# A change to a kernel

A Trainium2 kernel in Tile. Each change is traced through the code before it is run; then its result is given, and at the end why.

## The inputs

From the reference program:

~~~python
kernel_name = 'mk_seq_postln_d1_jaxref_r4_a0e41a'
_drawn_inputs = setup_inputs
def setup_inputs(seed: int=0):
    np.random.seed(seed)
    _w = jnp.asarray
    def _L0_attn_setup():
        import jax, jax.numpy as jnp
        import numpy as np
        D_MODEL, D_STATE, D_CONV, EXPAND = (256, 16, 4, 2)
        D_INNER = EXPAND * D_MODEL
        BATCH, SEQ = (2, 1024)
        key = jax.random.key(seed)
        ks = jax.random.split(key, 6)
        s = 0.02
        return {'input_tensor': jax.random.normal(ks[0], (BATCH, SEQ, D_MODEL), jnp.float32), 'W_in': jax.random.normal(ks[1], (D_MODEL, 2 * D_INNER), jnp.float32) * s, 'conv_w': jax.random.normal(ks[2], (D_INNER, 1, D_CONV), jnp.float32) * s, 'conv_b': jnp.zeros((D_INNER,), jnp.float32), 'W_x': jax.random.normal(ks[3], (D_INNER, 2 * D_STATE + 1), jnp.float32) * s, 'A_log': jnp.log(jnp.arange(1, D_STATE + 1, dtype=jnp.float32)), 'D_param': jnp.ones((D_INNER,), jnp.float32), 'W_out': jax.random.normal(ks[4], (D_INNER, D_MODEL), jnp.float32) * s}
    _L0_attn_in = _L0_attn_setup()
    def _L0_ffn_setup():
        import jax, jax.numpy as jnp
        import numpy as np
        D_MODEL, D_FF, N_EXP = (256, 1024, 8)
        key = jax.random.key(seed)
        ks = jax.random.split(key, 8)
        s = lambda fan_in: 1.0 / np.sqrt(fan_in)
        x = jax.random.normal(ks[0], (4, 512, D_MODEL), dtype=jnp.float32)
        Wr = jax.random.uniform(ks[1], (N_EXP, D_MODEL), jnp.float32, -s(D_MODEL), s(D_MODEL))
        br = jax.random.uniform(ks[2], (N_EXP,), jnp.float32, -s(D_MODEL), s(D_MODEL))
        W1 = jax.random.uniform(ks[3], (N_EXP, D_FF, D_MODEL), jnp.float32, -s(D_MODEL), s(D_MODEL))
        b1 = jax.random.uniform(ks[4], (N_EXP, D_FF), jnp.float32, -s(D_MODEL), s(D_MODEL))
        W2 = jax.random.uniform(ks[5], (N_EXP, D_MODEL, D_FF), jnp.float32, -s(D_FF), s(D_FF))
        b2 = jax.random.uniform(ks[6], (N_EXP, D_MODEL), jnp.float32, -s(D_FF), s(D_FF))
        return {'x': x, 'Wr': Wr, 'br': br, 'W1': W1, 'b1': b1, 'W2': W2, 'b2': b2}
    _L0_ffn_in = _L0_ffn_setup()
    _d = {'L0_attn_input_tensor': _L0_attn_in['input_tensor'], 'L0_attn_W_in': _L0_attn_in['W_in'], 'L0_attn_conv_w': _L0_attn_in['conv_w'], 'L0_attn_conv_b': _L0_attn_in['conv_b'], 'L0_attn_W_x': _L0_attn_in['W_x'], 'L0_attn_A_log': _L0_attn_in['A_log'], 'L0_attn_D_param': _L0_attn_in['D_param'], 'L0_attn_W_out': _L0_attn_in['W_out'], 'L0_ffn_Wr': _L0_ffn_in['Wr'], 'L0_ffn_br': _L0_ffn_in['br'], 'L0_ffn_W1': _L0_ffn_in['W1'], 'L0_ffn_b1': _L0_ffn_in['b1'], 'L0_ffn_W2': _L0_ffn_in['W2'], 'L0_ffn_b2': _L0_ffn_in['b2']}
    _x0 = _d['L0_attn_input_tensor']
    _d['L0_attn_input_tensor'] = jax.random.normal(jax.random.fold_in(jax.random.key(seed), 1), (1, 4096, 256), dtype=_x0.dtype)
    del _x0
    return _d
def setup_inputs(seed=0):
    import zlib
    import numpy as np
    out = dict(_drawn_inputs(seed))
    spreads = {'L0_attn_conv_b': (0.0, 0.354), 'L0_attn_D_param': (1.0, 0.6)}
    factors = {'L0_attn_W_in': 3.15,
     'L0_attn_conv_w': 8.0,
     'L0_attn_W_x': 8.0,
     'L0_attn_A_log': 8.0,
     'L0_attn_W_out': 2.937,
     'L0_ffn_b1': 4.035,
     'L0_ffn_b2': 3.17}
    for name, (base, spread) in spreads.items():
        noise = np.random.default_rng([zlib.crc32(name.encode()), seed]).standard_normal(out[name].shape)
        drawn = base * np.exp(spread * noise) if base else spread * noise
        out[name] = jnp.asarray(drawn.astype(out[name].dtype))
    for name, factor in factors.items():
        out[name] = (out[name] * factor).astype(out[name].dtype)
    return out
~~~

## The kernel

This version passes the check below. Parts that the changes do not touch are left out, as marked.

~~~python
from contextlib import ExitStack
import concourse.bass as bass
import concourse.tile as tile
from concourse import mybir
from concourse._compat import with_exitstack
from concourse.masks import make_identity
F32 = mybir.dt.float32
I32 = mybir.dt.int32
BF16 = mybir.dt.bfloat16
AF = mybir.ActivationFunctionType
ALU = mybir.AluOpType
AX = mybir.AxisListType
PSUM = bass.MemoryType.PSUM
DRAM = bass.MemoryType.DRAM
P = 128
T, D = 4096, 256
DI, NS, KC = 512, 16, 4
NE, FF = 8, 1024
TB = 512
NB = T // TB
JT = TB // P
NT = T // P
DC = D // P
CC = DI // P
FC = FF // P
NSB = (T + NE * (P - 1)) // P
EARLY = {n: -(-(n * TB - NE * (P - 1)) // P) for n in (3, 5, 6)}
SURE = 32
WARM = 12
AHEAD = 2
SLOTS = 3
RUN = -(-(SURE - EARLY[6]) // SLOTS)
ROOM = (8, 8, 8, 48, 48)
EXTRA, LESS, MORE = len(ROOM), min(ROOM), max(ROOM)
LONG = {EARLY[6] + SLOTS * n: n for n in range(EXTRA)}
assert EXTRA <= RUN and sorted(ROOM) == list(ROOM)
SELDOM = SURE - 4
EPS = 1e-5
Q, H = 32, 64
OFF = 2 * NE * T
XW = 2 * NS + 1
NM = NE + 1
LROWS = NE * T // P + 1
O2 = DC * FF
OB = O2 + FC * D
OC = OB + FC
WROW = OC + D
RD, RB, RC = 0, 32, 64
NR = RC + NS
ROUND = """
    project.0:0 gauge:1 gate:2 project.1:0 tokens_of:4 taps.0:0 gauge_out:1 taps.1:0
    project.2:0 project.3:0 taps.2:0 project_out.0:2 taps.3:0 rank:3 project_out.1:2
    project_out.2:2 blocks_of:3 look_weights:0 project.4:0 project.5:0 look_out:1
    project.6:0 scan:1 project_out.3:2 choose:2 look:0 project.7:0
"""
ROUNDS = 12
QUARTERS = {
    7: "030001202020010100010001000",
    8: "001000000010110110000000021",
    9: "100001011000101000000001001",
    10: "000000000000110000110000222",
    11: "000100000000000000000000000",
}
LOG_SERIES = (0.33333338, 0.19999444, 0.14308298, 0.1071537, 0.1214478)
@with_exitstack
# ... lines 66 to 82 left out
):
    nc = tc.nc
    ctx.enter_context(tc.manual_schedule(engines={mybir.EngineType.PE}))
    const = ctx.enter_context(tc.tile_pool(name="const", bufs=1))
    dram = ctx.enter_context(tc.tile_pool(name="dram", bufs=1, space=DRAM))
    ps = ctx.enter_context(tc.tile_pool(name="ps", bufs=3, space=PSUM))
    a2 = ctx.enter_context(tc.tile_pool(name="a2", bufs=2))
    a3 = ctx.enter_context(tc.tile_pool(name="a3", bufs=3))
    def bank(tag, name, bufs=None):
        return ps.tile([P, 512], F32, tag=tag, name=name, bufs=bufs)
    x1d = dram.tile([T + 1, D], F32, name="x1d")
    lists = dram.tile([LROWS * P, 1], I32, name="lists")
    st = {}
    def load(i):
        xTb = a2.tile([P, DC, TB], F32, tag="xTb", name=f"xTb{i}")
        at = slice(i * TB, (i + 1) * TB)
        if i:
            nc.sync.dma_start(xTb, xT[:, at].rearrange("(c p) t -> p c t", p=P))
        xb = a2.tile([P, JT, D + NM], F32, tag="xb", name=f"xb{i}")
        st[i] = {"xTb": xTb, "xb": xb}
    def load_rows(i):
        nc.sync.dma_start(
            st[i]["xb"][:, :, 0:D], x[i * TB : (i + 1) * TB, :].rearrange("(j p) d -> p j d", p=P)
        )
    load(0)
    win = const.tile([P, DC, 2 * DI], F32, name="win")
    first = TB // 2
    def columns(at):
        nc.sync.dma_start(win[:, :, at], W_in[:, at].rearrange("(c p) n -> p c n", p=P))
    for at in (slice(0, first), slice(first, TB)):
# ... lines 113 to 118 left out
    cw = const.tile([P, CC, KC], F32, name="cw")
    nc.scalar.dma_start(cw, conv_w.rearrange("(c p) k -> p c k", p=P))
    cb = const.tile([P, CC], F32, name="cb")
    nc.scalar.dma_start(cb, conv_b)
    columns(slice(DI, 2 * DI))
    wr = const.tile([P, DC, Q], F32, name="wr")
# ... lines 125 to 127 left out
    wx = const.tile([P, CC, H], F32, name="wx")
    nc.vector.memset(wx, 0.0)
    al = const.tile([NS, 1], F32, name="al")
    dp = const.tile([P, CC], F32, name="dp")
    wout = const.tile([P, CC, D + NM], F32, name="wout")
    brb = const.tile([P, NE], F32, name="brb")
    nega = const.tile([NS, 1], F32, name="nega")
    def load_later():
        nc.sync.dma_start(wx[:, :, 0:XW], W_x.rearrange("(c p) n -> p c n", p=P))
        nc.sync.dma_start(al, A_log)
        nc.sync.dma_start(dp, D_param)
        nc.sync.dma_start(woutT, W_outT.rearrange("(c p) n -> p c n", p=P))
        nc.sync.dma_start(wout[:, :, 0:D], W_out.rearrange("(c p) d -> p c d", p=P))
        nc.sync.dma_start(brb, br.to_broadcast([P, NE]))
        nc.sync.dma_start(x1d[T : T + 1, :], parts_[P - 1 : P, 0:D])
        nc.sync.dma_start(lists.rearrange("(p n) one -> p (n one)", p=P), noone)
    eps = const.tile([P, 1], F32, name="eps")
    nc.gpsimd.memset(eps, EPS)
    ident = const.tile([P, P], F32, name="ident")
    make_identity(nc, ident)
    ones = const.tile([P, P], F32, name="ones")
    nc.gpsimd.memset(ones, 1.0)
    idle = bank("tr", "idle", 2)
    for n in range(WARM):
        nc.tensor.transpose(idle[:, n % 4 * P : (n % 4 + 1) * P], ident, ident)
    def iota(shape, pattern, base, channel, name, dtype=F32):
        t = const.tile(shape, dtype, name=name)
        nc.gpsimd.iota(
            t, pattern=pattern, base=base, channel_multiplier=channel,
            allow_small_or_imprecise_dtypes=True,
        )
        return t
    back = iota([P, NE], [[-1, NE]], NE, 0, "back")
    part = iota([P, 1], [[0, 1]], 0, 1, "part")
    blockno = iota([P, NSB], [[P, NSB]], 0, 0, "blockno")
    blockoff = iota([P, NSB], [[P, NSB]], OFF, 0, "blockoff")
    tokenno = iota([P, NT], [[P, NT]], 0, 1, "tokenno", I32)
    noone = iota([P, LROWS], [[0, LROWS]], T, 0, "noone", I32)
    oneb = const.tile([P, P], BF16, name="oneb")
    nc.vector.tensor_copy(oneb, ones)
    trib = const.tile([P, P], BF16, name="trib")
    nc.gpsimd.affine_select(
        trib, oneb, pattern=[[1, P]], compare_op=ALU.is_gt, fill=0.0, base=0,
        channel_multiplier=-1,
    )
    sr = const.tile([P, JT, NR], F32, name="sr")
    nc.gpsimd.memset(sr, 0.0)
    parts_ = const.tile([P, TB], F32, name="parts_")
    nc.gpsimd.memset(parts_, 0.0)
    ones8 = const.tile([P, NE], F32, name="ones8")
    nc.gpsimd.memset(ones8, 1.0)
    earlier = const.tile([P, NB + 1, NE], BF16, name="earlier")
# ... lines 180 to 183 left out
    def layernorm(pool, rows, done, name):
        n = rows.shape[0]
        st = pool.tile([P, 6], F32, tag="st", name=f"st{name}")[0:n, :]
        nc.vector.bn_stats(st, rows)
        mv = pool.tile([P, 2], F32, tag="mv", name=f"mv{name}")[0:n, :]
        nc.vector.bn_aggr(mv, st)
        sd = pool.tile([P, 1], F32, tag="sd", name=f"sd{name}")[0:n, :]
        nc.scalar.activation(sd, mv[:, 1:2], AF.Sqrt, bias=eps[0:n, :])
        nc.vector.reciprocal(sd, sd)
        nc.vector.tensor_scalar(done, rows, mv[:, 0:1], sd, ALU.subtract, ALU.mult)
    index, weights, further = {}, {}, {}
    taken = iota([P, NE], [[T, NE]], 0, 0, "taken")
    held = []
    spare = const.tile([1, NSB - SURE], I32, name="spare")
    expertno = iota([P, NE], [[1, NE]], 0, 0, "expertno")
    r1 = ctx.enter_context(tc.tile_pool(name="r1", bufs=1))
    def order(b0, b):
        if b0 == EARLY[6] and b < SURE - b0:
            b = b % SLOTS * RUN + b // SLOTS
        return slice(b, b + 1)
    def table(b0, nb, columns, rows, early):
        def small(tag, shape, dtype=F32):
            return r1.tile([P, *shape], dtype, tag=tag, name=f"{tag}{b0}")
        def wide(a, n=nb):
            return a.unsqueeze(1).to_broadcast([P, n, NE])
        def number(n):
            return blockno[:, 0:n].unsqueeze(2).to_broadcast([P, n, NE])
        pn = bank("tr", f"pn{b0}", 2)
        nc.tensor.matmul(
            pn[:, 0:NE], lhsT=oneb, rhs=earlier[:, columns, :], start=True, stop=True
        )
        up = small("up", [NE], I32)
        nc.vector.tensor_scalar(
            up, pn[:, 0:NE], 0.0 if early else float(P - 1), None, ALU.add
        )
        nc.vector.tensor_scalar(up, up, -P, None, ALU.bitwise_and)
        whole = small("whole", [NE])
        nc.vector.tensor_tensor(whole, up, taken, ALU.subtract)
        longer = 0 if early else EXTRA
        if longer:
            def down(tag, rows):
                t = small(tag, [NE], I32)
                nc.vector.tensor_scalar(t, pn[:, 0:NE], float(P - 1 - rows), None, ALU.add)
                nc.vector.tensor_scalar(t, t, -P, None, ALU.bitwise_and)
                return t
# ... lines 229 to 272 left out
            )
            used = small("used", [longer])
            nc.vector.tensor_reduce(used, mine, AX.X, ALU.add)
            nc.vector.scalar_tensor_tensor(
                blockno[:, 0:longer], used, -float(OFF), blockno[:, 0:longer], ALU.mult, ALU.add
            )
            nc.vector.tensor_scalar(key, low, -float(P + OFF), None, ALU.add)
            nc.vector.tensor_tensor(key, key, at, ALU.subtract)
            nc.vector.tensor_tensor(mine, mine, wide(key, longer), ALU.mult)
            row_of = small("row_of", [longer])
            nc.vector.tensor_reduce(row_of, mine, AX.X, ALU.add)
        ends = small("ends", [NE])
        nc.vector.tensor_tensor_scan(ends, ones8, whole, 0.0, ALU.mult, ALU.add)
        starts = small("starts", [NE])
        nc.vector.tensor_tensor(starts, ends, whole, ALU.subtract)
        if not early:
            total = const.tile([1, 1], I32, name="total")
# ... lines 290 to 294 left out
        if longer:
            nc.vector.tensor_scalar(shift, shift, base[:, 2:3], None, ALU.subtract)
        past = small("past", [nb, NE])
        nc.vector.tensor_tensor(past, wide(ends), number(nb), ALU.is_le)
        here = small("here", [nb, NE])
        nc.vector.tensor_tensor(here, wide(starts), number(nb), ALU.is_le)
        nc.vector.tensor_tensor(here, here, past, ALU.subtract)
        nc.vector.tensor_tensor(here, here, wide(shift), ALU.mult)
        row = small("row", [nb + longer])
        nc.vector.tensor_reduce(row[:, 0:nb], here, AX.X, ALU.add)
        if longer:
            nc.vector.tensor_tensor(row[:, 0:longer], row[:, 0:longer], row_of, ALU.add)
            nc.vector.tensor_scalar(
                row[:, longer:nb], row[:, longer:nb], base[:, 0:1], None, ALU.subtract
            )
            nc.vector.scalar_tensor_tensor(
                row[:, nb:], row_of, float(P), blockoff[:, 0:longer], ALU.add, ALU.add
            )
        nc.vector.tensor_tensor(row[:, 0:nb], row[:, 0:nb], blockoff[:, 0:nb], ALU.add)
        n = nb + longer
        own = small("own", [n])[0:n, :]
        nc.vector.tensor_tensor(own, row[0:n, :], ident[0:n, 0:n], ALU.mult)
        line = small("line", [1])[0:n, :]
        nc.vector.tensor_reduce(line, own, AX.X, ALU.add)
        lineno = small("lineno", [1], I32)[0:n, :]
        nc.vector.tensor_scalar(lineno, line, 1.0 / P, float(LROWS - 1), ALU.mult, ALU.min)
        entries = small("entries", [P], I32)[0:n, :]
        nc.gpsimd.indirect_dma_start(
            out=entries, out_offset=None,
            in_=lists.rearrange("(r c) one -> r (c one)", c=P),
            in_offset=bass.IndirectOffsetOnAxis(ap=lineno, axis=0),
        )
        eb = small("eb", [nb])
        nc.vector.tensor_reduce(eb, past, AX.X, ALU.add)
        if longer:
            nc.vector.tensor_tensor(eb[:, 0:longer], eb[:, 0:longer], expert_of, ALU.add)
        nc.vector.tensor_scalar(eb, eb, float(P), None, ALU.mult)
        if not early:
            nc.vector.tensor_scalar(
                spare, eb[0:1, SURE - b0 : NSB - b0], float((NE - 1) * P), None, ALU.min
# ... lines 335 to 340 left out
        widx = const.tile([P, nb], I32, name=f"widx{b0}")
        nc.vector.tensor_scalar(widx, eb, part, None, ALU.add)
        for b in range(min(nb, SURE - b0)):
            weights[b0 + b] = widx[:, order(b0, b)]
        if early:
            left = small("left", [NE])
            nc.vector.tensor_scalar(left, starts, -1.0, float(nb * P), ALU.mult, ALU.add)
            nc.vector.scalar_tensor_tensor(left, left, 0.0, whole, ALU.max, ALU.min)
            nc.vector.tensor_tensor(taken, taken, left, ALU.add)
        def lookup():
            pi = bank("tr", f"pi{b0}", 2)
            numbers = small("numbers", [P])[0:n, :]
            nc.vector.tensor_copy(numbers, entries)
            nc.tensor.transpose(pi[:, 0:n], numbers, ident[0:n, 0:n])
            tidx = const.tile([P, n], I32, name=f"tidx{b0}")
            nc.vector.tensor_copy(tidx, pi[:, 0:n])
            for b in range(nb):
                index[b0 + b] = rows, tidx[:, order(b0, b)]
            for b, x in LONG.items() if longer else ():
                further[b] = tidx[:, nb + x : nb + x + 1]
        return lookup
    m2 = ctx.enter_context(tc.tile_pool(name="m2", bufs=2))
    m3 = ctx.enter_context(tc.tile_pool(name="m3", bufs=3))
    held_weights = [const.tile([P, WROW], F32, name=f"we{n}") for n in range(SLOTS)]
    woutT = held_weights[-1][:, 0 : DC * DI].rearrange("p (c n) -> p c n", c=DC)
    def router_weights():
        pw = bank("tr", "pw", 2)
        for dc in range(DC):
            nc.tensor.matmul(
                pw[:, 0:NE], lhsT=ones, rhs=wr[:, dc, 0:NE], start=(dc == 0), stop=(dc == DC - 1)
            )
        mean = const.tile([P, NE], F32, name="mean")
        nc.vector.tensor_scalar(mean, pw[:, 0:NE], 1.0 / D, None, ALU.mult)
        nc.vector.tensor_tensor(
            wr[:, :, 0:NE], wr[:, :, 0:NE], mean.unsqueeze(1).to_broadcast([P, DC, NE]),
            ALU.subtract,
        )
    xgs, wes, turned, hid, last, open_, ys = {}, {}, {}, {}, {}, {}, {}
    xgf, openf, yf, ends_, wide_, xss, seldom_in = {}, {}, {}, {}, {}, {}, []
    current = 0
    def gather(to, rows, at):
        nc.gpsimd.indirect_dma_start(
            out=to, out_offset=None, in_=x1d[0:rows, :],
            in_offset=bass.IndirectOffsetOnAxis(ap=at, axis=0),
        )
    def prefetch(b):
        for n in range(b, min(b + AHEAD, SURE - 1) + 1):
            if n in index and n not in xgs:
                xgs[n] = m3.tile([P, D], F32, tag="xg", name=f"xg{n}", bufs=4)
                gather(xgs[n], *index[n])
                if n in LONG:
                    ends_[n] = a2.tile([P, CC, KC - 1 + TB], F32, tag="xc", name=f"long{n}")
                    ends_[n] = ends_[n].rearrange("p c t -> p (c t)")
                    gather(ends_[n][:, 0:D], index[n][0], further[n])
                    xgf[n] = ends_[n][:, 0:D]
            if n in weights and n not in wes:
                wes[n] = held_weights[n % SLOTS]
                nc.gpsimd.indirect_dma_start(
                    out=wes[n][:, :], out_offset=None, in_=experts,
                    in_offset=bass.IndirectOffsetOnAxis(ap=weights[n], axis=0),
                    bounds_check=NE * P - 1, oob_is_err=False,
                )
    def more_of(b):
        return ROOM[LONG[b]] if b in LONG else 0
    def tile_of(b):
        return Q if more_of(b) <= Q else H
    def buffer(b):
        if b not in wide_:
            wide_[b] = a3.tile([P, CC, TB], F32, tag="sg", name=f"wide{b}")
            wide_[b] = wide_[b].rearrange("p c t -> p (c t)")
        return wide_[b]
    def seldom_rows():
        if not seldom_in:
            rows = a3.tile([P, CC, TB], F32, tag="cv", name="seldom")
            seldom_in.append(rows.rearrange("p c t -> p (c t)"))
        return seldom_in[0]
    def turn(b):
        n = P + more_of(b)
        px = bank("tr", f"pg{b}", 2)
        for dc in range(DC):
            at = slice(dc * P, (dc + 1) * P)
            nc.tensor.transpose(px[:, at], xgs[b][:, at], ident)
            if b in LONG:
                nc.tensor.transpose(px[:, D + dc * P : D + (dc + 1) * P], xgf[b][:, at], ident)
        if b in LONG:
            turned[b] = buffer(b)[:, FC * n : (FC + DC) * n]
        elif b >= SURE:
            turned[b] = seldom_rows()[:, (NSB - SURE) * D :][:, 0 : DC * P]
        else:
            turned[b] = m2.tile([P, DC * P], F32, tag="xgT", name=f"xgT{b}")
        for at, rows in ((0, P), (P, n - P)):
            if rows:
                first = DC * at
                nc.vector.tensor_copy(
                    turned[b].rearrange("p (c t) -> p c t", t=n)[:, :, at : at + rows],
                    px[:, first : first + D].rearrange("p (c t) -> p c t", t=P)[:, :, 0:rows],
                )
    def hidden(b, half):
        we, xgT, w = wes[b], turned[b], P + more_of(b)
        if half == 0:
            if b in LONG:
                hid[b] = buffer(b)[:, 0 : FC * w].rearrange("p (c t) -> p c t", t=w)
            else:
                hid[b] = m2.tile([P, FC, P], F32, tag="hT", name=f"hT{b}")
        hT = hid[b]
        per = 512 // P if b not in LONG else 2
# ... lines 447 to 465 left out
    def close(b, half):
        we, hT = wes[b], hid[b]
        if half == 0:
            open_[b] = bank("o", f"pe{b}")
        py = open_[b]
        def out_weights(fc):
            return we[:, O2 + fc * D : O2 + (fc + 1) * D]
# ... lines 473 to 479 left out
        if b in LONG:
            openf[b], n, w = bank("o", f"pf{b}"), more_of(b), tile_of(b)
            for fc in range(FC):
                g = fc * w % P
                nc.tensor.matmul(
                    openf[b][g : g + n, 0:D], lhsT=hT[:, fc, P:], rhs=out_weights(fc),
                    start=(fc < P // w), stop=(fc >= FC - P // w), tile_position=(0, g),
                )
        xss[b] = m2.tile([P, D], F32, tag="xs", name=f"xs{b}")
        with tc.issue_after(last[b].ins):
            nc.vector.tensor_tensor(xss[b], xgs[b], we[:, OC : OC + D], ALU.add)
        if b != SELDOM:
            finish(b)
    def finish(b):
        we, py, xs = wes[b], open_[b], xss[b]
        r = m2.tile([P, D], F32, tag="r", name=f"r{b}")
        nc.vector.tensor_tensor(r, py[:, 0:D], xs, ALU.add)
        ys[b] = m2.tile([P, D], F32, tag="y", name=f"y{b}")
        layernorm(m2, r, ys[b], f"m{b}")
        if b in LONG:
            m = more_of(b)
            xs, r, yf[b] = (ends_[b][0:m, n * D : (n + 1) * D] for n in (1, 2, 3))
            nc.vector.tensor_tensor(xs, xgf[b][0:m, :], we[0:m, OC : OC + D], ALU.add)
            for g in range(0, P, tile_of(b)):
                nc.vector.tensor_tensor(r, openf[b][g : g + m, 0:D], r if g else xs, ALU.add)
            layernorm(m2, r, yf[b], f"f{b}")
    def scatter(b):
        for rows, at in ((ys[b], index[b][1]), *(((yf[b], further[b][0 : more_of(b), :]),) if b in LONG else ())):
            moved = nc.gpsimd.indirect_dma_start(
                out=out, out_offset=bass.IndirectOffsetOnAxis(ap=at, axis=0),
                in_=rows, in_offset=None, bounds_check=T - 1, oob_is_err=False,
            )
            tc.declare_no_dep(moved.ins, group="rows", reason="blocks have no row in common")
            tc.add_to_no_dep_group("rows", moved.ins)
    def seldom():
        with tc.If(held[1] > (SURE - EARLY[6]) * P, preferred_fallthrough_block=False):
            with tc.For_i(0, NSB - SURE) as n:
                b = SURE
                at = seldom_rows()[:, bass.ds(n * D, D)]
                wes[b] = held_weights[SELDOM % SLOTS]
                row = nc.values_load(
                    spare[0:1, bass.ds(n, 1)], engines=[mybir.EngineType.SP],
                    min_val=0, max_val=(NE - 1) * P,
                )
                nc.sync.dma_start(wes[b], experts[bass.ds(row, P), :])
                one = m2.tile([P, D], F32, tag="y", name="seldom_x")
                nc.sync.dma_start(one, at)
# ... lines 527 to 533 left out
    def blocks():
        nonlocal current
        for b in range(SURE):
            current = b
            if b - 1 == SELDOM:
                seldom()
                finish(SELDOM)
            prefetch(b)
            if SELDOM - 6 <= b < SELDOM - 2:
                for n in range(SURE + b - SELDOM + 6, NSB, 4):
                    gather(seldom_rows()[:, (n - SURE) * D : (n - SURE + 1) * D], *index[n])
            if 0 < b:
                scatter(b - 1)
            for n in range(b + 2, NSB, 2) if b >= SURE - 2 else ():
                ys[n] = seldom_rows()[:, (n - SURE) * D : (n - SURE + 1) * D]
                scatter(n)
            if b not in turned:
                turn(b)
            hidden(b, 0)
# ... lines 553 to 562 left out
    def expert(n=1):
        for _ in range(n):
            next(quarters)
    def taps(i, c):
        acc, xc = st[i]["acc", c], st[i]["xc"]
        for k in range(KC - 1):
            nc.vector.scalar_tensor_tensor(
                acc, xc[:, c, k : k + TB], cw[:, c, k : k + 1], acc, ALU.mult, ALU.add
            )
    banks = {}
    def urgent(step):
        def ahead(i):
            with tc.high_priority():
                step(i)
        return ahead
    def project(i, c):
        s = st[i]
        xTb = s["xTb"]
        if c == 0:
            if i == 0:
                s["xc"] = a2.tile([P, CC, KC - 1 + TB], F32, tag="xc", name="xc0")
                nc.gpsimd.memset(s["xc"][:, :, 0 : KC - 1], 0.0)
            s["cv"] = a3.tile([P, CC, TB], F32, tag="cv", name=f"cv{i}")
            s["sg"] = a3.tile([P, CC, TB], F32, tag="sg", name=f"sg{i}")
        xc, cv, sg = s["xc"], s["cv"], s["sg"]
        def products(c, at):
            if c not in banks:
                banks[c] = bank("mm", f"pm{i}_{c}")
            for dc in range(DC):
                nc.tensor.matmul(
                    banks[c][:, at], lhsT=win[:, dc, c * P : (c + 1) * P], rhs=xTb[:, dc, at],
                    start=(dc == 0), stop=(dc == DC - 1),
                )
# ... lines 596 to 605 left out
        else:
            nc.scalar.copy(xc[:, c, KC - 1 :], pm)
            acc = a3.tile([P, TB], F32, tag="acc", name=f"acc{i}_{c}")
# ... lines 609 to 615 left out
        if c == CC and i + 1 < NB:
            after = st[i + 1]["xc"] = a2.tile(
# ... lines 618 to 621 left out
    def gauge(i):
        s_, cv = st[i], st[i]["cv"]
        px = bank("tr", f"px{i}", 2)
        for c in range(CC):
            g = c % 2 * H
            nc.tensor.matmul(
                px[g : g + H, :], lhsT=wx[:, c, :], rhs=cv[:, c, :],
                start=(c < 2), stop=(c >= CC - 2), tile_position=(0, g),
            )
        s_["pxs"] = a2.tile([P, TB], F32, tag="pxs", name=f"pxs{i}", bufs=1)
        nc.scalar.copy(s_["pxs"], px)
    @urgent
    def gauge_out(i):
# ... lines 635 to 640 left out
        def by_state(a):
            return a.unsqueeze(2).to_broadcast([P, JT, NS])
        xd = a2.tile([P, JT, XW], F32, tag="xd", name=f"xd{i}", bufs=1)
        parts = a2.tile([P, JT, 2, XW], F32, tag="parts", name=f"parts{i}", bufs=1)
# ... lines 645 to 648 left out
        e = a2.tile([P, JT], F32, tag="e", name=f"e{i}")
# ... lines 650 to 655 left out
        s = a2.tile([P, JT], F32, tag="s", name=f"s{i}")
# ... lines 657 to 659 left out
        w = a2.tile([P, JT], F32, tag="w", name=f"w{i}")
        nc.vector.tensor_tensor(w, s, s, ALU.mult)
        q = a2.tile([P, JT], F32, tag="q", name=f"q{i}")
# ... lines 663 to 666 left out
        delta = a2.tile([P, JT], F32, tag="delta", name=f"delta{i}")
# ... lines 668 to 675 left out
    def scan(i):
# ... lines 677 to 681 left out
        dA = a2.tile([NS, TB], F32, tag="dA", name=f"dA{i}", bufs=1)
        nc.scalar.activation(dA, pt[RD : RD + NS, :], AF.Exp, scale=nega)
        dBx = a2.tile([NS, TB], F32, tag="dBx", name=f"dBx{i}", bufs=1)
        nc.vector.tensor_tensor(dBx, pt[RB : RB + NS, :], cv[0:NS, 0, :], ALU.mult)
        h = a2.tile([NS, TB], F32, tag="h", name=f"h{i}")
# ... lines 687 to 692 left out
        for n in range(2):
# ... lines 694 to 697 left out
            )
    def upper(rows):
        return parts_[rows, :].bitcast(BF16).rearrange("p (t two) -> p t two", two=2)[:, :, 1]
    @urgent
    def gate(i):
        cv, sg = st[i]["cv"], st[i]["sg"]
        py = bank("o", f"py{i}")
        nc.tensor.matmul(py, lhsT=oneb, rhs=upper(slice(0, P)), start=True, stop=True)
        for c in range(CC):
            nc.vector.scalar_tensor_tensor(
                cv[:, c, :], cv[:, c, :], dp[:, c : c + 1], py, ALU.mult, ALU.add
            )
            eng = nc.vector if c in ((0, 1, 2, 3) if i >= NB - 2 else (1, 2, 3)) else nc.gpsimd
            eng.tensor_tensor(sg[:, c, :], cv[:, c, :], sg[:, c, :], ALU.mult)
    rxs = {}
    def look(i):
        prx = bank("tr", f"prx{i}", 2)
        n = TB // 2
        rows = woutT if i == "w" else st[i]["xTb"]
# ... lines 717 to 724 left out
        rxs[i] = a2.tile([P, n], F32, tag="rx", name=f"rx{i}", bufs=3)
        nc.scalar.copy(rxs[i], prx[:, 0:n])
    @urgent
    def look_out(i):
# ... lines 729 to 733 left out
        rows = wout if i == "w" else st[i]["xb"]
        beside = rows[:, :, D : D + NM].rearrange("p (h s) e -> p h s e", s=2)
        parts = a2.tile([P, 2, DC, 2, NM], F32, tag="rparts", name=f"rparts{i}", bufs=1)
# ... lines 737 to 740 left out
    def project_out(i, j):
        s_, sg, xb = st[i], st[i]["sg"], st[i]["xb"]
        po = bank("o", f"po{i}_{j}")
        for c in range(CC):
            nc.tensor.matmul(
                po[:, 0 : D + NM], lhsT=sg[:, c, j * P : (j + 1) * P], rhs=wout[:, c, :],
                start=(c == 0), stop=(c == CC - 1),
            )
        nc.vector.tensor_tensor(xb[:, j, :], po[:, 0 : D + NM], xb[:, j, :], ALU.add)
        if j == 0:
            s_["sq"] = a2.tile([P, JT], F32, tag="sqa", name=f"sqa{i}")
        squares = a2.tile([P, D], F32, tag="sta", name=f"sta{i}_{j}")
        nc.scalar.activation(
            squares, xb[:, j, 0:D], AF.Square, bias=xb[:, j, D + NE : D + NM],
            accum_out=s_["sq"][:, j : j + 1],
        )
        if j < JT - 1:
            return
        sd = s_["sd"] = a2.tile([P, JT], F32, tag="sda", name=f"sda{i}")
        nc.scalar.activation(sd, s_["sq"], AF.Sqrt, scale=1.0 / D, bias=eps)
        nc.vector.reciprocal(sd, sd)
        nm = a2.tile([P, JT], F32, tag="nma", name=f"nma{i}")
        nc.vector.tensor_tensor(nm, xb[:, :, D + NE], sd, ALU.mult)
        x1 = a2.tile([P, JT, D], F32, tag="x1", name=f"x1{i}", bufs=1)
        for j in range(JT):
            nc.scalar.activation(
                x1[:, j, :], xb[:, j, 0:D], AF.Identity,
                scale=sd[:, j : j + 1], bias=nm[:, j : j + 1],
            )
        nc.sync.dma_start(
            x1d[i * TB : (i + 1) * TB, :].rearrange("(j p) d -> p j d", p=P), x1
        )
    def choose(i):
        sd = st[i]["sd"]
        def by_expert(a):
            return a.unsqueeze(2).to_broadcast([P, JT, NE])
        def by_token(a):
            return a.unsqueeze(1).to_broadcast([P, JT, NE])
        lg = a2.tile([P, JT, NE], F32, tag="lg", name=f"lg{i}")
        nc.vector.tensor_tensor(lg, st[i]["xb"][:, :, D : D + NE], by_expert(sd), ALU.mult)
        nc.vector.tensor_tensor(lg, lg, by_token(brb), ALU.add)
        best = a2.tile([P, JT], F32, tag="best", name=f"best{i}")
        nc.vector.tensor_reduce(best, lg, AX.X, ALU.max)
        nc.vector.tensor_tensor(lg, lg, by_expert(best), ALU.is_equal)
        nc.vector.tensor_tensor(lg, lg, by_token(back), ALU.mult)
        nc.vector.tensor_reduce(best, lg, AX.X, ALU.max)
        oh = a2.tile([P, JT, NE], BF16, tag="oh", name=f"oh{i}")
        nc.vector.tensor_tensor(oh, by_token(back), by_expert(best), ALU.is_equal)
        here = a2.tile([P, NE], F32, tag="here", name=f"here{i}")
        nc.vector.tensor_reduce(here, oh.rearrange("p j e -> p e j"), AX.X, ALU.add)
        nc.vector.tensor_tensor(earlier[:, i + 1, :], earlier[:, i, :], here, ALU.add)
        st[i]["oh"], st[i]["best"] = oh, best
    @urgent
    def rank(i):
# ... lines 795 to 809 left out
        rk = a2.tile([P, JT, NE], F32, tag="rk", name=f"rk{i}")
        nc.vector.tensor_tensor(rk, prv.rearrange("p (j e) -> p j e", e=NE), oh, ALU.mult)
        nc.vector.tensor_reduce(best, rk, AX.X, ALU.add)
        at = a2.tile([P, JT], I32, tag="at", name=f"at{i}")
        nc.vector.tensor_copy(at, best)
        for j in range(JT):
            moved = nc.gpsimd.indirect_dma_start(
                out=lists, out_offset=bass.IndirectOffsetOnAxis(ap=at[:, j : j + 1], axis=0),
                in_=tokenno[:, i * JT + j : i * JT + j + 1], in_offset=None,
            )
            tc.declare_no_dep(moved.ins, group="lists", reason="tokens have no place in common")
            tc.add_to_no_dep_group("lists", moved.ins)
    lookups = {}
    @urgent
    def blocks_of(i):
        done = len(weights)
        if i + 1 in EARLY:
            lookups[i] = table(done, EARLY[i + 1] - done, i + 1, (i + 1) * TB, True)
        elif i == NB - 1:
            lookups[i] = table(done, NSB - done, NB, T + 1, False)
        prefetch(current)
    @urgent
    def tokens_of(i):
        if i in lookups:
            lookups[i]()
            prefetch(current)
    def have(i):
        return 0 <= i < NB
    steps = dict(
        project=project, taps=taps, gauge=gauge, gauge_out=gauge_out, scan=scan, gate=gate,
        look=look, look_out=look_out, project_out=project_out, choose=choose, rank=rank,
        blocks_of=blocks_of, tokens_of=tokens_of,
    )
    for r in range(ROUNDS):
        if have(r + 1):
            load(r + 1)
        if r == 0:
# ... lines 847 to 868 left out
    for _ in quarters:
# ... lines 870 to 874 left out
def kernel(**inputs):
# ... lines 876 to 878 left out
    def given(name):
        return np.asarray(inputs[name])
# ... lines 881 to 902 left out
    args = [
        nc.dram_tensor(k, v.shape, mybir.dt.from_np(v.dtype), kind="ExternalInput").ap()
        for k, v in arrays.items()
    ]
    args.append(nc.dram_tensor("out_0", (T, D), F32, kind="ExternalOutput").ap())
# ... lines 908 to 912 left out
~~~

## The check

Each version is built for the chip and then run in the instruction-level simulator with its race detector on. The run must end, and the outputs must be finite and agree with the reference within bounds. A version can fail by a data race, a semaphore race, a deadlock, NaN or inf, wrong values, a read of memory that it has not written, or a refusal by the build. The simulator fills memory that was never written with NaN and refuses most reads of bytes that still belong to an earlier tile. Tile gives a tile its slot at its first write; tiles of one tag take their slots in the order in which the code first writes them, while other ready work may be reordered; a deadlock over slots is found when the kernel is built. The race detector takes semaphore waits and drains, with what follows from them, as order. Queue order serves between TensorE's matmuls and transposes, except in the row-tile case below; on another engine it does not order a compute instruction's write after an earlier compute instruction's read, whatever the distance. It also counts as data races, when nothing orders them, two engines on one PSUM bank and 32-partition quadrant, reads included; two matmuls from different row tiles of one tiling mode into one bank and quadrant; and two Pool instructions in which different Q7 cores both read or both write the same 16 partitions, the cores being counted from each operand's start partition. A wait on an engine's compute instruction covers its earlier compute instructions. Most reads of SBUF or PSUM bytes last written under another tensor's name are refused, padding included.

## Change 1, to the kernel above

~~~diff
--- before.py
+++ after.py
@@ -40,7 +40,9 @@
 OFF = 2 * NE * T
 XW = 2 * NS + 1
 NM = NE + 1
-LROWS = NE * T // P + 1
+ROW = D + 16
+X1S = 2
+NOONE = NE * T
 O2 = DC * FF
 OB = O2 + FC * D
 OC = OB + FC
@@ -48,18 +50,18 @@
 RD, RB, RC = 0, 32, 64
 NR = RC + NS
 ROUND = """
-    project.0:0 gauge:1 gate:2 project.1:0 tokens_of:4 taps.0:0 gauge_out:1 taps.1:0
-    project.2:0 project.3:0 taps.2:0 project_out.0:2 taps.3:0 rank:3 project_out.1:2
-    project_out.2:2 blocks_of:3 look_weights:0 project.4:0 project.5:0 look_out:1
-    project.6:0 scan:1 project_out.3:2 choose:2 look:0 project.7:0
+    project.0:0 gauge:1 gate:2 project.1:0 taps.0:0 gauge_out:1 taps.1:0 project.2:0
+    project.3:0 taps.2:0 project_out.0:2 taps.3:0 rank:3 project_out.1:2 project_out.2:2
+    blocks_of:3 look_weights:0 project.4:0 project.5:0 look_out:1 project.6:0 scan:1
+    project_out.3:2 choose:2 look:0 project.7:0
 """
 ROUNDS = 12
 QUARTERS = {
-    7: "030001202020010100010001000",
-    8: "001000000010110110000000021",
-    9: "100001011000101000000001001",
-    10: "000000000000110000110000222",
-    11: "000100000000000000000000000",
+    7: "03001202020010100010001000",
+    8: "00100000010110110000000021",
+    9: "10001011000101000000001001",
+    10: "00000000000110000110000222",
+    11: "00010000000000000000000000",
 }
 LOG_SERIES = (0.33333338, 0.19999444, 0.14308298, 0.1071537, 0.1214478)
 @with_exitstack
@@ -90,8 +92,7 @@
     a3 = ctx.enter_context(tc.tile_pool(name="a3", bufs=3))
     def bank(tag, name, bufs=None):
         return ps.tile([P, 512], F32, tag=tag, name=name, bufs=bufs)
-    x1d = dram.tile([T + 1, D], F32, name="x1d")
-    lists = dram.tile([LROWS * P, 1], I32, name="lists")
+    x1d = dram.tile([NE * T + 1, ROW], F32, name="x1d")
     st = {}
     def load(i):
         xTb = a2.tile([P, DC, TB], F32, tag="xTb", name=f"xTb{i}")
@@ -139,8 +140,7 @@
         nc.sync.dma_start(woutT, W_outT.rearrange("(c p) n -> p c n", p=P))
         nc.sync.dma_start(wout[:, :, 0:D], W_out.rearrange("(c p) d -> p c d", p=P))
         nc.sync.dma_start(brb, br.to_broadcast([P, NE]))
-        nc.sync.dma_start(x1d[T : T + 1, :], parts_[P - 1 : P, 0:D])
-        nc.sync.dma_start(lists.rearrange("(p n) one -> p (n one)", p=P), noone)
+        nc.sync.dma_start(x1d[NOONE : NOONE + 1, :], noone)
     eps = const.tile([P, 1], F32, name="eps")
     nc.gpsimd.memset(eps, EPS)
     ident = const.tile([P, P], F32, name="ident")
@@ -162,7 +162,12 @@
     blockno = iota([P, NSB], [[P, NSB]], 0, 0, "blockno")
     blockoff = iota([P, NSB], [[P, NSB]], OFF, 0, "blockoff")
     tokenno = iota([P, NT], [[P, NT]], 0, 1, "tokenno", I32)
-    noone = iota([P, LROWS], [[0, LROWS]], T, 0, "noone", I32)
+    x1s = [const.tile([P, JT, ROW], F32, name=f"x1{n}") for n in range(X1S)]
+    for x1 in x1s:
+        nc.gpsimd.memset(x1[:, :, D:ROW], 0.0)
+    noone = const.tile([1, ROW], F32, name="noone")
+    nc.gpsimd.memset(noone, 0.0)
+    nc.gpsimd.memset(noone[:, D : D + 1].bitcast(I32), T)
     oneb = const.tile([P, P], BF16, name="oneb")
     nc.vector.tensor_copy(oneb, ones)
     trib = const.tile([P, P], BF16, name="trib")
@@ -191,7 +196,7 @@
         nc.scalar.activation(sd, mv[:, 1:2], AF.Sqrt, bias=eps[0:n, :])
         nc.vector.reciprocal(sd, sd)
         nc.vector.tensor_scalar(done, rows, mv[:, 0:1], sd, ALU.subtract, ALU.mult)
-    index, weights, further = {}, {}, {}
+    index, weights, further, token = {}, {}, {}, {}
     taken = iota([P, NE], [[T, NE]], 0, 0, "taken")
     held = []
     spare = const.tile([1, NSB - SURE], I32, name="spare")
@@ -201,7 +206,7 @@
         if b0 == EARLY[6] and b < SURE - b0:
             b = b % SLOTS * RUN + b // SLOTS
         return slice(b, b + 1)
-    def table(b0, nb, columns, rows, early):
+    def table(b0, nb, columns, early):
         def small(tag, shape, dtype=F32):
             return r1.tile([P, *shape], dtype, tag=tag, name=f"{tag}{b0}")
         def wide(a, n=nb):
@@ -212,6 +217,9 @@
         nc.tensor.matmul(
             pn[:, 0:NE], lhsT=oneb, rhs=earlier[:, columns, :], start=True, stop=True
         )
+        if not early:
+            counts = small("counts", [NE])
+            nc.vector.tensor_copy(counts, pn[:, 0:NE])
         up = small("up", [NE], I32)
         nc.vector.tensor_scalar(
             up, pn[:, 0:NE], 0.0 if early else float(P - 1), None, ALU.add
@@ -276,6 +284,9 @@
             nc.vector.scalar_tensor_tensor(
                 blockno[:, 0:longer], used, -float(OFF), blockno[:, 0:longer], ALU.mult, ALU.add
             )
+            lim = small("lim", [nb + longer])
+            nc.vector.tensor_tensor(whose, mine, wide(counts, longer), ALU.mult)
+            nc.vector.tensor_reduce(lim[:, nb:], whose, AX.X, ALU.add)
             nc.vector.tensor_scalar(key, low, -float(P + OFF), None, ALU.add)
             nc.vector.tensor_tensor(key, key, at, ALU.subtract)
             nc.vector.tensor_tensor(mine, mine, wide(key, longer), ALU.mult)
@@ -299,6 +310,13 @@
         here = small("here", [nb, NE])
         nc.vector.tensor_tensor(here, wide(starts), number(nb), ALU.is_le)
         nc.vector.tensor_tensor(here, here, past, ALU.subtract)
+        if longer:
+            held_by = small("held_by", [nb, NE])
+            nc.vector.tensor_tensor(held_by, here, wide(counts), ALU.mult)
+            nc.vector.tensor_reduce(lim[:, 0:nb], held_by, AX.X, ALU.add)
+            nc.vector.tensor_tensor(
+                lim[:, 0:longer], lim[:, 0:longer], lim[:, nb:], ALU.add
+            )
         nc.vector.tensor_tensor(here, here, wide(shift), ALU.mult)
         row = small("row", [nb + longer])
         nc.vector.tensor_reduce(row[:, 0:nb], here, AX.X, ALU.add)
@@ -312,18 +330,18 @@
             )
         nc.vector.tensor_tensor(row[:, 0:nb], row[:, 0:nb], blockoff[:, 0:nb], ALU.add)
         n = nb + longer
-        own = small("own", [n])[0:n, :]
-        nc.vector.tensor_tensor(own, row[0:n, :], ident[0:n, 0:n], ALU.mult)
-        line = small("line", [1])[0:n, :]
-        nc.vector.tensor_reduce(line, own, AX.X, ALU.add)
-        lineno = small("lineno", [1], I32)[0:n, :]
-        nc.vector.tensor_scalar(lineno, line, 1.0 / P, float(LROWS - 1), ALU.mult, ALU.min)
-        entries = small("entries", [P], I32)[0:n, :]
-        nc.gpsimd.indirect_dma_start(
-            out=entries, out_offset=None,
-            in_=lists.rearrange("(r c) one -> r (c one)", c=P),
-            in_offset=bass.IndirectOffsetOnAxis(ap=lineno, axis=0),
-        )
+        tidx = const.tile([P, n], I32, name=f"tidx{b0}")
+        if early:
+            nc.vector.tensor_scalar(tidx, row, part, None, ALU.add)
+        else:
+            nc.vector.tensor_scalar(row, row, part, None, ALU.add)
+            nc.vector.tensor_tensor(lim, row, lim, ALU.is_lt)
+            nc.vector.scalar_tensor_tensor(row, row, -float(NOONE), lim, ALU.add, ALU.mult)
+            nc.vector.tensor_scalar(tidx, row, float(NOONE), None, ALU.add)
+        for b in range(nb):
+            index[b0 + b] = tidx[:, order(b0, b)]
+        for b, x in LONG.items() if longer else ():
+            further[b] = tidx[:, nb + x : nb + x + 1]
         eb = small("eb", [nb])
         nc.vector.tensor_reduce(eb, past, AX.X, ALU.add)
         if longer:
@@ -347,18 +365,6 @@
             nc.vector.tensor_scalar(left, starts, -1.0, float(nb * P), ALU.mult, ALU.add)
             nc.vector.scalar_tensor_tensor(left, left, 0.0, whole, ALU.max, ALU.min)
             nc.vector.tensor_tensor(taken, taken, left, ALU.add)
-        def lookup():
-            pi = bank("tr", f"pi{b0}", 2)
-            numbers = small("numbers", [P])[0:n, :]
-            nc.vector.tensor_copy(numbers, entries)
-            nc.tensor.transpose(pi[:, 0:n], numbers, ident[0:n, 0:n])
-            tidx = const.tile([P, n], I32, name=f"tidx{b0}")
-            nc.vector.tensor_copy(tidx, pi[:, 0:n])
-            for b in range(nb):
-                index[b0 + b] = rows, tidx[:, order(b0, b)]
-            for b, x in LONG.items() if longer else ():
-                further[b] = tidx[:, nb + x : nb + x + 1]
-        return lookup
     m2 = ctx.enter_context(tc.tile_pool(name="m2", bufs=2))
     m3 = ctx.enter_context(tc.tile_pool(name="m3", bufs=3))
     held_weights = [const.tile([P, WROW], F32, name=f"we{n}") for n in range(SLOTS)]
@@ -378,21 +384,22 @@
     xgs, wes, turned, hid, last, open_, ys = {}, {}, {}, {}, {}, {}, {}
     xgf, openf, yf, ends_, wide_, xss, seldom_in = {}, {}, {}, {}, {}, {}, []
     current = 0
-    def gather(to, rows, at):
+    def gather(to, at):
         nc.gpsimd.indirect_dma_start(
-            out=to, out_offset=None, in_=x1d[0:rows, :],
+            out=to, out_offset=None, in_=x1d,
             in_offset=bass.IndirectOffsetOnAxis(ap=at, axis=0),
         )
     def prefetch(b):
         for n in range(b, min(b + AHEAD, SURE - 1) + 1):
             if n in index and n not in xgs:
-                xgs[n] = m3.tile([P, D], F32, tag="xg", name=f"xg{n}", bufs=4)
-                gather(xgs[n], *index[n])
+                xgs[n] = m3.tile([P, ROW], F32, tag="xg", name=f"xg{n}", bufs=4)
+                gather(xgs[n], index[n])
+                token[n] = xgs[n][:, D : D + 1].bitcast(I32)
                 if n in LONG:
                     ends_[n] = a2.tile([P, CC, KC - 1 + TB], F32, tag="xc", name=f"long{n}")
                     ends_[n] = ends_[n].rearrange("p c t -> p (c t)")
-                    gather(ends_[n][:, 0:D], index[n][0], further[n])
-                    xgf[n] = ends_[n][:, 0:D]
+                    xgf[n] = ends_[n][:, 3 * D : 3 * D + ROW]
+                    gather(xgf[n], further[n])
             if n in weights and n not in wes:
                 wes[n] = held_weights[n % SLOTS]
                 nc.gpsimd.indirect_dma_start(
@@ -424,8 +431,6 @@
                 nc.tensor.transpose(px[:, D + dc * P : D + (dc + 1) * P], xgf[b][:, at], ident)
         if b in LONG:
             turned[b] = buffer(b)[:, FC * n : (FC + DC) * n]
-        elif b >= SURE:
-            turned[b] = seldom_rows()[:, (NSB - SURE) * D :][:, 0 : DC * P]
         else:
             turned[b] = m2.tile([P, DC * P], F32, tag="xgT", name=f"xgT{b}")
         for at, rows in ((0, P), (P, n - P)):
@@ -487,7 +492,7 @@
                 )
         xss[b] = m2.tile([P, D], F32, tag="xs", name=f"xs{b}")
         with tc.issue_after(last[b].ins):
-            nc.vector.tensor_tensor(xss[b], xgs[b], we[:, OC : OC + D], ALU.add)
+            nc.vector.tensor_tensor(xss[b], xgs[b][:, 0:D], we[:, OC : OC + D], ALU.add)
         if b != SELDOM:
             finish(b)
     def finish(b):
@@ -498,13 +503,16 @@
         layernorm(m2, r, ys[b], f"m{b}")
         if b in LONG:
             m = more_of(b)
-            xs, r, yf[b] = (ends_[b][0:m, n * D : (n + 1) * D] for n in (1, 2, 3))
-            nc.vector.tensor_tensor(xs, xgf[b][0:m, :], we[0:m, OC : OC + D], ALU.add)
+            xs, r, yf[b] = (ends_[b][0:m, n * D : (n + 1) * D] for n in (0, 1, 2))
+            nc.vector.tensor_tensor(xs, xgf[b][0:m, 0:D], we[0:m, OC : OC + D], ALU.add)
             for g in range(0, P, tile_of(b)):
                 nc.vector.tensor_tensor(r, openf[b][g : g + m, 0:D], r if g else xs, ALU.add)
             layernorm(m2, r, yf[b], f"f{b}")
     def scatter(b):
-        for rows, at in ((ys[b], index[b][1]), *(((yf[b], further[b][0 : more_of(b), :]),) if b in LONG else ())):
+        further_rows = ()
+        if b in LONG:
+            further_rows = ((yf[b], xgf[b][0 : more_of(b), D : D + 1].bitcast(I32)),)
+        for rows, at in ((ys[b], token[b]), *further_rows):
             moved = nc.gpsimd.indirect_dma_start(
                 out=out, out_offset=bass.IndirectOffsetOnAxis(ap=at, axis=0),
                 in_=rows, in_offset=None, bounds_check=T - 1, oob_is_err=False,
@@ -515,7 +523,7 @@
         with tc.If(held[1] > (SURE - EARLY[6]) * P, preferred_fallthrough_block=False):
             with tc.For_i(0, NSB - SURE) as n:
                 b = SURE
-                at = seldom_rows()[:, bass.ds(n * D, D)]
+                at = seldom_rows()[:, bass.ds(n * ROW, D)]
                 wes[b] = held_weights[SELDOM % SLOTS]
                 row = nc.values_load(
                     spare[0:1, bass.ds(n, 1)], engines=[mybir.EngineType.SP],
@@ -541,11 +549,13 @@
             prefetch(b)
             if SELDOM - 6 <= b < SELDOM - 2:
                 for n in range(SURE + b - SELDOM + 6, NSB, 4):
-                    gather(seldom_rows()[:, (n - SURE) * D : (n - SURE + 1) * D], *index[n])
+                    rows = seldom_rows()[:, (n - SURE) * ROW : (n - SURE + 1) * ROW]
+                    gather(rows, index[n])
+                    token[n] = rows[:, D : D + 1].bitcast(I32)
             if 0 < b:
                 scatter(b - 1)
             for n in range(b + 2, NSB, 2) if b >= SURE - 2 else ():
-                ys[n] = seldom_rows()[:, (n - SURE) * D : (n - SURE + 1) * D]
+                ys[n] = seldom_rows()[:, (n - SURE) * ROW : (n - SURE) * ROW + D]
                 scatter(n)
             if b not in turned:
                 turn(b)
@@ -761,15 +771,15 @@
         nc.vector.reciprocal(sd, sd)
         nm = a2.tile([P, JT], F32, tag="nma", name=f"nma{i}")
         nc.vector.tensor_tensor(nm, xb[:, :, D + NE], sd, ALU.mult)
-        x1 = a2.tile([P, JT, D], F32, tag="x1", name=f"x1{i}", bufs=1)
+        x1 = x1s[i % X1S]
+        nc.gpsimd.tensor_copy(
+            x1[:, :, D].bitcast(I32), tokenno[:, i * JT : (i + 1) * JT]
+        )
         for j in range(JT):
             nc.scalar.activation(
-                x1[:, j, :], xb[:, j, 0:D], AF.Identity,
+                x1[:, j, 0:D], xb[:, j, 0:D], AF.Identity,
                 scale=sd[:, j : j + 1], bias=nm[:, j : j + 1],
             )
-        nc.sync.dma_start(
-            x1d[i * TB : (i + 1) * TB, :].rearrange("(j p) d -> p j d", p=P), x1
-        )
     def choose(i):
         sd = st[i]["sd"]
         def by_expert(a):
@@ -814,31 +824,25 @@
         nc.vector.tensor_copy(at, best)
         for j in range(JT):
             moved = nc.gpsimd.indirect_dma_start(
-                out=lists, out_offset=bass.IndirectOffsetOnAxis(ap=at[:, j : j + 1], axis=0),
-                in_=tokenno[:, i * JT + j : i * JT + j + 1], in_offset=None,
-            )
-            tc.declare_no_dep(moved.ins, group="lists", reason="tokens have no place in common")
-            tc.add_to_no_dep_group("lists", moved.ins)
-    lookups = {}
+                out=x1d, out_offset=bass.IndirectOffsetOnAxis(ap=at[:, j : j + 1], axis=0),
+                in_=x1s[i % X1S][:, j, :], in_offset=None,
+            )
+            tc.declare_no_dep(moved.ins, group="placed", reason="tokens have no place in common")
+            tc.add_to_no_dep_group("placed", moved.ins)
     @urgent
     def blocks_of(i):
         done = len(weights)
         if i + 1 in EARLY:
-            lookups[i] = table(done, EARLY[i + 1] - done, i + 1, (i + 1) * TB, True)
+            table(done, EARLY[i + 1] - done, i + 1, True)
         elif i == NB - 1:
-            lookups[i] = table(done, NSB - done, NB, T + 1, False)
+            table(done, NSB - done, NB, False)
         prefetch(current)
-    @urgent
-    def tokens_of(i):
-        if i in lookups:
-            lookups[i]()
-            prefetch(current)
     def have(i):
         return 0 <= i < NB
     steps = dict(
         project=project, taps=taps, gauge=gauge, gauge_out=gauge_out, scan=scan, gate=gate,
         look=look, look_out=look_out, project_out=project_out, choose=choose, rank=rank,
-        blocks_of=blocks_of, tokens_of=tokens_of,
+        blocks_of=blocks_of,
     )
     for r in range(ROUNDS):
         if have(r + 1):
~~~

### Trace

1. The diff, in order.
- Constants: `LROWS` goes; `ROW = D + 16 = 272`, `X1S = 2`, `NOONE = NE * T = 32768` come in.
- `ROUND` and `QUARTERS`: `tokens_of` and one digit per string go.
- DRAM: `lists` goes, `x1d` becomes [32769, 272].
- `load_later`: row `NOONE` is written from `noone`.
- `const`: two `x1s` tiles [128, 4, 272]; `noone` is [1, 272].
- `table`: `counts`, `lim`, `held_by` come; `own`, `line`, `lineno`, `entries`, `lookup`, `numbers` go; `tidx` is computed directly.
- `gather`, `prefetch`: `xg` is [128, 272]; `token` is bitcast column 256; `xgf` moves to 3*D of `long`.
- `turn`: block `SURE` uses tag `xgT`.
- `finish`, `scatter`, `seldom`, `blocks`: new offsets, token indices from gathered rows.
- `project_out`, `rank`: Pool copies the token number; rows are scattered into `x1d` by place.

2. Digits. `ROUND` had 27 entries with `tokens_of` and now has 26. The strings lose one digit each, at the fifth position, where `tokens_of` stood: in round 7, "03000" becomes "0300". The counts agree.

3. Do early gathers read unwritten rows? `EARLY` is ceil(520/128) = 5, ceil(1544/128) = 13, ceil(2056/128) = 17. Early `up` rounds `pn` down to a multiple of 128, so only full blocks count. At most 127 tokens per expert are lost, so the full blocks number at least those values. Every row of an early block is placed by `rank`, which stands before `blocks_of` in the round for the same i. The gather names all of `x1d`, so Tile records the read after the scatters. Closed by the rounding line.

4. Late table. `taken` starts at e*T and `whole` is `up - taken`, so `pn` carries e*T plus the count. `lim` is therefore an absolute end, comparable with `row + part`. An unused block has `here` zero: `lim` is 0, `row` is at least `OFF`, `is_lt` gives 0, and `tidx` becomes 32768. A used long block has `blockno` lowered by `OFF`, so `here` is zero there and `lim[:, 0:longer]` takes its value from `lim[:, nb:]`. The extra columns when not in use also yield 32768. All integers stay under 2^24, exact in the fp32 arithmetic that the Trainium skill gives for VectorE.

5. Row 32768: `noone` is zero with int 4096 in column 256. A scatter with index 4096 against `bounds_check=T - 1` and `oob_is_err=False` writes nothing. Columns 257 to 271 of real rows are zero from the memset of `x1s`, so no NaN is carried.

6. `x1s` reuse. `rank(i)` runs in round i+3 before `project_out.3` of block i+1 in the same round, and block i+2 writes the same buffer a round later still. Tile sees both accesses and orders them. The four scatters share group "placed", the same form as the old "lists", with gathers outside the group.

7. Slots of `xg`. `prefetch(b)` first writes up to b+2, needing the slot of b-2. Its new last reader, `scatter(b - 2)`, was issued in iteration b-1. Tiles b-1 to b+2 occupy four slots, and `bufs=4`. For `long`, `scatter` already read `yf` in the same tile. Its pieces 0..768 and 768..1040 lie within 2060 elements and do not overlap.

8. Seldom blocks. `NSB` is 5112 // 128 = 39, so there are 7 blocks and 7*272 = 1904 elements of 2048. Results go to the first 256 columns of each and leave the token. `turned` no longer fits behind them, and now takes `xgT`; block 29 is in `LONG` and holds none of that tag. Lines of `seldom` are left out, so its loop body is not judged.

9. Does SBUF still have room? `x1s` take 2*4352 = 8704 bytes where the old `x1` took 4096, so growth must be added up. Tiles are padded to 32 bytes per partition.
- `const`: `we` 3*17440 = 52320; `win` 8192; `x1s` 8704; `wout` 4256; `parts_` 2048; `sr` 1280; `noone` 1088; `wx` 1024; `ident` and `ones` 1024; `oneb` and `trib` 512; `wr` 256; `blockno`, `blockoff`, `earlier` 480; `tokenno` 128; `widx` 192; `tidx` 224; `cw` 64; fourteen small ones at 32 each, 448. Sum 82240.
- `a2`: `xTb` 8192; `xb` 8512; `xc` 16512; `pxs` 2048; `xd` 544; `parts` 1056; `dA`, `dBx`, `h` 8192; `rx` 3072; `rparts` 288; `sta` 2048; the five small gauge tiles 320; `sqa`, `sda`, `nma` 192; `lg`, `best`, `oh`, `here`, `rk`, `at` 832. Sum 51808.
- `a3`: `cv` 24576, `sg` 24576, `acc` 6144. Sum 55296.
- `m2`: `hT` 8192; `xgT`, `xs`, `r`, `y` 8192; statistics 192. Sum 16576.
- `m3`: 4*1088 = 4352.

That is 210272 bytes before `r1`.

10. `r1`: `past`, `here`, `held_by` are 22*8*4 = 704 each, 2112. `lim` and `row` are 128 each, `eb` 96. `counts`, `up`, `whole`, `used`, `row_of`, `ends`, `starts`, `left` are 256. Sum 2720, total 212992. `mine` and `whose`, five by eight, add 160 each by their use, and `key`, `low`, `at`, `expert_of`, `shift`, `base` add about 32 each: roughly 213500. Their allocations are in left-out lines, and other left-out tiles can only add.

11. The limit. The Trainium skill's SBUF page gives 224 KiB active less 16 KiB of descriptor scratch, about 208 KiB usable: 212992 bytes. The old version: subtract 4608 (`x1`), 32 (`noone`), 256 (`xg`) and 864 (`counts`, `lim`, `held_by`), add 1216 for the removed `r1` tags, which gives about 209000. It fits; the new one overshoots by around 500 bytes. All these pools enter `ctx` and live to the end, so their sums stand side by side.

12. Operands. The Pool copy has SBUF on both sides, same-width int32, with exact values; `counts` is a VectorE read of PSUM. Nothing illegal appears there.

13. Weighing. Indices, tokens, slots and orders close. The one place left is space: the printed tiles reach the limit and the partly hidden `r1` tiles go past it. The margin is small and the usable figure is stated as approximate, so the forecast is a refusal by the build for lack of SBUF, with moderate confidence.

Verdict before the run: the build refuses it (chance of passing: 42 in 100).

### Result

The version was refused by the build.

~~~text
ValueError: Not enough space for pool "m3" with 4.25 kb per partition, max_allocated=0 in MemoryType.SB. There was 3.375 kb per partition left
  Pool allocated at kernel.py:369
  line 913, in kernel: mamba_moe(tc, *args)
~~~

## Trying a fix

Steps 9 to 11 foresaw it. Pool `m3` needs 4.25 kb, the four `xg` slots; 3.375 kb is left, 896 bytes short. The private `noone` tile costs 1088 bytes for one DMA source row, and an idle `x1s` row can hold it.

~~~diff
--- before.py
+++ after.py
@@ -166,5 +166,5 @@
     for x1 in x1s:
         nc.gpsimd.memset(x1[:, :, D:ROW], 0.0)
-    noone = const.tile([1, ROW], F32, name="noone")
+    noone = x1s[X1S - 1][0:1, 0, :]
     nc.gpsimd.memset(noone, 0.0)
     nc.gpsimd.memset(noone[:, D : D + 1].bitcast(I32), T)
~~~

Space left becomes 3456 + 1088 = 4544 bytes against 4352, so `m3` fits with 192 over. The borrowed row is first rewritten by `project_out` of block 1, which Tile orders after the DMA to row `NOONE`; that block restores columns 0 to 256, and the rest stays zero. The new risk is `load_later` being called later than `wout` implies. A second fault behind the build refusal, in the dynamic loop or the scatters, weighs more. Chance of passing: 77 in 100.

The patched version passed the check.

The run confirms that 1088 freed bytes cover the shortage; the patched version was not run on a chip. The patch cures the fault for the check. It adds an order: the writes of `project_out` for block 1 into the borrowed row of `x1s[1]` now wait for the DMA to row `NOONE` that reads it. That `load_later` is called before them was a guess at left-out lines, likely from `wout`; the pass agrees with it.

## Why change 1 failed

The message decides it: a pool must fit in the SBUF bytes that remain per partition.

By net growth, the printed tiles give: `x1s` +4608 over the single `x1`, `noone` +32, `xg` +256, and `counts`, `lim` and `held_by` +864, less 1216 for the removed `r1` tags, in all 4544. The kernel before the change therefore had 4544 − 896 = 3648 bytes spare, by this count, which protected the same pools there.

On a chip. The build refuses this version, so no program exists and nothing reaches a chip.

The trace in hindsight. The forecast was right, for the right cause. Steps 9 to 11 decided it: the printed tiles recount to 212992 bytes with the listed `r1` tiles, exactly 208 KiB. Step 11 is off: "overshoots by around 500 bytes"; the shortage is 896. The sizes added in step 10 for `mine`, `whose` and the six small tiles rested on left-out allocations and were marked so; step 8 left the loop body of `seldom` unjudged. The refusal answers the question of step 13 whether the pools fit; the message does not print the usable figure itself. The patched version leaves the indices, tokens and orders of steps 3 to 7 untouched, and its pass agrees with them for the inputs of the check.

To carry over. When a change adds or widens tiles in a nearly full SBUF, add all pools up in padded bytes per partition and compare the net growth with the spare room.
